# A change to a kernel

A Trainium2 kernel in raw Bass. Each change is traced through the code before it is run; then its result is given, and at the end why.

## The inputs

From the reference program:

~~~python
kernel_name = 'mk_seq_preln_d1_jaxref_r4_e9ffb5'
~~~

The reference program's inputs, by name, type and shape:

~~~text
L0_attn_x: float32 [2, 2048, 256]
L0_attn_Wq: float32 [256, 256]
L0_attn_bq: float32 [256]
L0_attn_Wk: float32 [256, 256]
L0_attn_bk: float32 [256]
L0_attn_Wv: float32 [256, 256]
L0_attn_bv: float32 [256]
L0_attn_Wo: float32 [256, 256]
L0_attn_bo: float32 [256]
L0_attn_decay_params: float32 [16, 2]
L0_attn_mix_weights: float32 [16, 2]
L0_ffn_W1: float32 [1024, 256]
L0_ffn_b1: float32 [1024]
L0_ffn_W2: float32 [256, 1024]
L0_ffn_b2: float32 [256]
~~~

## The kernel

This version passes the check below. Parts that the changes do not touch are left out, as marked.

~~~python
from contextlib import ExitStack
import concourse.bass as bass
from concourse import mybir
F32 = mybir.dt.float32
F16 = mybir.dt.float16
ALU = mybir.AluOpType
ACT = mybir.ActivationFunctionType
AX = mybir.AxisListType
P = 128
BATCH, SEQ, EMBED = 2, 2048, 256
HEADS, HEAD_DIM, DECAYS = 16, 16, 2
FF = 4 * EMBED
EC = EMBED // P
FC = FF // P
BLOCKS = SEQ // P
PAIRS = HEADS // 2
STEPS = BATCH * PAIRS
GROUP = 512
TILES = GROUP // P
GROUPS = BATCH * SEQ // GROUP
HALF = SEQ // 2
LEVELS = (1024, 512, 256, 128)
RAW = len(LEVELS)
ROWS = DECAYS * HEAD_DIM
# ... lines 25 to 27 left out
SCALE = 32.0
W_SCALE = 64.0
# ... lines 30 to 36 left out
def normalize(nc, dve, x, out, stats, mv, rstd, spare, step, sqrt_in, sqrt_out, sqrt_count, last):
# ... lines 38 to 44 left out
    nc.vector.tensor_scalar(rstd[:], mv[:, :, 1], LN_EPS, None, ALU.add).then_inc(sqrt_in, 1)
    dve.wait_ge(sqrt_out, sqrt_count)
    step(nc.vector.reciprocal(rstd[:], rstd[:]))
    for t in range(TILES):
        ins = nc.vector.tensor_scalar(out[:, t], x[:, t], mv[:, t, 0:1], rstd[:, t:t + 1], ALU.subtract, ALU.mult)
    last(ins)
def spread_hat(eng, scr, first, last):
    row = scr["hat_row"][first:last]
    return eng.dma_start(scr["hat"][first:last].rearrange("h p x -> p h x"),
                         row.unsqueeze(0).broadcast_to([P, last - first, 2 * P]))
def for_groups(eng, body):
    with eng.Fori(0, GROUPS // 2 - 1) as i:
        for u in range(2):
            body(2 * i + u, u, 2)
    body(GROUPS - 2, 0, 1)
    body(GROUPS - 1, 1, 0)
class PairBuilder:
    CHUNKS = 2 * (RAW + 1)
    def __init__(self, nc, scr, sb, sem):
        self.nc, self.scr = nc, scr
        self.hi = sb("hi", [P, RAW + 1, SEQ], F16)
        self.lo = sb("lo", [P, RAW + 1, SEQ], F16)
# ... lines 67 to 72 left out
    def load(self, sp, pair):
        half = P // 2
        tables = self.scr["table"].rearrange("(k h s) n x -> k h s n x", k=2, s=2)
        for k, name in enumerate(("q", "k")):
# ... lines 77 to 94 left out
    def factors(self, level, side):
        hs = LEVELS[level]
        part = self.table[:, 2 * HALF - hs:2 * HALF] if side == 0 else self.table[:, 0:hs]
        return lead(part, HALF // hs)
# ... lines 99 to 105 left out
    def w_turned(self):
        return (self.hi[:, 0].rearrange("p (c f) -> p c f", c=EC), self.hi[:, 1].rearrange("p (c e) -> p c e", c=FC))
# ... lines 108 to 111 left out
    def ternary(self):
        return self.hi[:, 2], self.hi[:, 3]
    def sums_home(self):
        home = self.lo[:].rearrange("p l x -> p (l x)").bitcast(F32)
        size = 2 * EC * GROUP
        sums = [home[:, u * size:(u + 1) * size].rearrange("p (c r x) -> p c r x", c=EC, r=2) for u in range(2)]
        return sums, home[:, 2 * size:2 * size + EC * GROUP].rearrange("p (c x) -> p c x", c=EC)
    def below(self):
        return self.hi[:, 4]
    def multiply(self, ops, c):
        level, side = self.at(c)
        ops.tensor_tensor(self.source(c), self.half_view(self.qk[:], level, side),
                          self.factors(level, side), ALU.mult).then_inc(self.decayed_ready, 1)
    def cast(self, act, c, builds):
        level, side = self.at(c)
        if level < RAW:
            act.wait_ge(self.decayed_ready, (self.CHUNKS - 2) * builds + c - 1)
        self.nc.scalar.copy(self.half_view(self.hi[:, level], level, side), self.source(c)).then_inc(self.hi_ready, 1)
    def rest(self, eng, ops, c, builds):
        level, side = self.at(c)
        eng.wait_ge(self.hi_ready, self.CHUNKS * builds + c + 1)
# ... lines 133 to 139 stand in the diff
        def sem(name):
            return ctx.enter_context(nc.semaphore(name))
        wn = sb("wn", [P, 4, EC, EMBED])
        wo_turned = sb("wo_turned", [P, EC, EMBED])
        w_hi = sb("w_hi", [P, 3, EC, EMBED], F16)
        w_lo = sb("w_lo", [P, 3, EC, EMBED], F16)
        bv_all = sb("bv_all", [P, EMBED])
        qbias = sb("qbias", [P, 2])
# ... lines 148 to 158 left out
        x = sb("x_tokens", [P, 2, TILES, EMBED])
        xt_hi = sb("xt_hi", [P, 2, EC, GROUP], F16)
        xt_lo = sb("xt_lo", [P, 2, EC, GROUP], F16)
        q_out = sb("q_out", [P, 2, 2, GROUP])
        k_out = sb("k_out", [P, 2, 2, GROUP])
# ... lines 164 to 168 left out
        turn = ctx.enter_context(nc.psum_tensor("turn", [P, EC, GROUP], F32))
        v_bank = ctx.enter_context(nc.psum_tensor("v_bank", [P, 2, 512], F32))
        qk_bank = ctx.enter_context(nc.psum_tensor("qk_bank", [P, 4, GROUP], F32))
# ... lines 172 to 174 left out
        w_turned, w_taken, w_lo_ready = sem("w_turned"), sem("w_taken"), sem("w_lo_ready")
# ... lines 176 to 189 left out
        HALF_GROUPS = GROUPS // BATCH
# ... lines 191 to 193 left out
        def _(sp):
            def load_x(g, u):
                sp.dma_start(x[:, u], x_groups[g]).then_inc(x_loaded[u], QUADS)
            def store(b, at, kb, g, u, x_after=True):
# ... lines 198 to 205 left out
                for m in range(2):
                    sp.dma_start(scr["k"][b, m, :, bass.ds(at, GROUP)], k_out[:, u, m, :]).then_inc(stored[u], QUADS)
                for m in range(2):
                    sp.dma_start(scr["q"][b, m, :, bass.ds(at, GROUP)], q_out[:, u, m, :]).then_inc(stored[u], QUADS)
# ... lines 210 to 217 left out
            with sp.Fori(0, HALF_GROUPS // 2) as i:
                for u in range(2):
                    g = 2 * i + u
                    store(0, i * (2 * GROUP) + u * GROUP, i * (2 * TILES) + u * TILES, g, u)
# ... lines 222 to 226 left out
            for g in range(HALF_GROUPS, GROUPS):
                u = g % 2
                at = (g - HALF_GROUPS) * GROUP
                store(1, at, at // P, g, u, x_after=g + 3 < GROUPS)
            for u in range(2):
                sp.wait_ge(stored[u], (GROUPS // 2 + 1) * STORES * QUADS)
            sp.wait_ge(hat_spread, QUADS)
        @block.gpsimd
        def _(pool):
# ... lines 236 to 240 left out
            then(nc.gpsimd.memset(ident[:], 0.0))
            nc.gpsimd.affine_select(out=ident[:], in_=ident[:], compare_op=ALU.not_equal, fill=1.0, base=0,
                                    pattern=[[-1, P]], channel_multiplier=1).then_inc(ident_done, 1)
            nc.gpsimd.memset(v_out[:, 0, :, :, HEAD_DIM:ROWS], W_SCALE).then_inc(ones_done, 1)
            nc.gpsimd.memset(v_out[:, 1, :, :, HEAD_DIM:ROWS], W_SCALE).then_inc(ones_done, 1)
            pool.wait_ge(ident_done, 1)
            nc.gpsimd.tensor_copy(keep["ident16"][:], ident[:])
            pool.wait_ge(w_in, 4 * QUADS)
            for fc in range(EC):
                nc.gpsimd.tensor_copy(wo_turned[:, fc].rearrange("p (c d h) -> p c d h", c=EC, d=HEAD_DIM),
                                      wn[:, 3, fc].rearrange("p (c h d) -> p c d h", c=EC, d=HEAD_DIM)).then_inc(wo_ready, 1)
# ... lines 252 to 256 left out
            while n < HALF // 2:
                ins = nc.gpsimd.tensor_tensor(power[:, :, n + 1:2 * n + 1], power[:, :, 1:1 + n],
                                              power[:, :, n:n + 1].broadcast_to([SIDES, DECAYS, n]), ALU.mult)
                down = power[:, :, 2 * HALF - n:2 * HALF]
                ins = nc.gpsimd.tensor_tensor(power[:, :, 2 * HALF - 2 * n:2 * HALF - n], down,
                                              down[:, :, 0:1].broadcast_to([SIDES, DECAYS, n]), ALU.mult)
# ... lines 263 to 266 left out
            nc.gpsimd.tensor_tensor(mixed[:, :, 0], power[:, :, n], mix_h[:], ALU.mult)
            then(nc.gpsimd.tensor_tensor(mixed[:, :, 1], power[:, :, 2 * HALF - n], mix_h[:], ALU.mult))
            nc.gpsimd.tensor_tensor(power[:, :, n + 1:2 * n], power[:, :, 1:n],
                                    mixed[:, :, 0:1].broadcast_to([SIDES, DECAYS, n - 1]), ALU.mult)
            then(nc.gpsimd.tensor_tensor(power[:, :, 2 * HALF - 2 * n:2 * HALF - n], high,
                                         mixed[:, :, 1:2].broadcast_to([SIDES, DECAYS, n]), ALU.mult))
            for part, width in ((low, n + 1), (high, n)):
                nc.gpsimd.tensor_tensor(part, part, mix_h[:].unsqueeze(2).broadcast_to([SIDES, DECAYS, width]), ALU.mult
# ... lines 275 to 279 left out
            for at, n, first in sides:
                nc.gpsimd.tensor_tensor(hat_part[:, at:at + n], power[0:HEADS, 0, first:first + n],
                                        mix_hat[:, 0:1].broadcast_to([HEADS, n]), ALU.mult)
                ins = nc.gpsimd.tensor_tensor(hat[:, at:at + n], power[0:HEADS, 1, first:first + n],
                                              mix_hat[:, 1:2].broadcast_to([HEADS, n]), ALU.mult)
            then(ins)
            nc.gpsimd.tensor_tensor(hat[:, 0:2 * P - 1], hat[:, 0:2 * P - 1], hat_part[:, 0:2 * P - 1],
                                    ALU.add).then_inc(hat_ready, 1)
# ... lines 288 to 290 left out
        def _(dve):
# ... lines 292 to 305 left out
            def x_t_of(g, u):
                dve.wait_ge(xt_act, g + 2)
                dve.wait_ge(qk_done, 4 * g + 4)
                nc.vector.tensor_tensor(xt_lo[:, u], turn[:], xt_hi[:, u], ALU.subtract).then_inc(xt_dve, 1)
# ... lines 310 to 314 left out
            nc.vector.tensor_scalar(mix_h[:], mix_h[:], mix_hm[:, 0:1], None, ALU.subtract).then_inc(mix_diff, 1)
            nc.vector.tensor_scalar(decay_h[:], decay_h[:], 0.01, 0.9999, ALU.max, ALU.min).then_inc(decay_ready, 1)
            nc.vector.tensor_scalar(kbias[:], k_bias_in[:], SCALE, None, ALU.mult)
            nc.vector.tensor_scalar(qbias[:], q_bias_in[:], SCALE, None, ALU.mult).then_inc(bias_ready, 1)
            nc.vector.tensor_scalar(bv_all[:], bv_all[:], W_SCALE, None, ALU.mult)
            dve.wait_ge(mix_exp, 1)
            first(nc.vector.tensor_reduce(mix_hm[:], mix_h[:], AX.X, ALU.add))
            first(nc.vector.reciprocal(mix_hm[:], mix_hm[:]))
            first(nc.vector.tensor_scalar(mix_h[:], mix_h[:], mix_hm[:, 0:1], None, ALU.mult))
# ... lines 324 to 333 stand in the diff
            def product(c):
                if c == 2:
                    dve.wait_ge(builder.qk_in, builder.loaded(0))
                if c >= 4:
                    dve.wait_ge(builder.lo_ready, c - 1)
                builder.multiply(nc.vector, c)
            def rest(c):
                builder.rest(dve, nc.vector, c, 0)
            def body(g, u, more):
                dve.wait_ge(stored[u], STORES * QUADS * (g // 2 + 1))
                for h in range(2):
                    dve.wait_ge(v_done, 2 * g + h + 1)
                    nc.vector.tensor_tensor(
# ... lines 347 to 349 left out
                        .broadcast_to([P, 2, HEADS, HEAD_DIM]), ALU.add).then_inc(v_taken, 1)
# ... lines 351 to 380 left out
        def _(act):
# ... lines 382 to 387 left out
            act.dma_start(bv_all[:], bass.AP(a["bv"].tensor, 0, [[0, P], [1, EMBED]])).then_inc(small_in, QUADS)
            for name, tile in (("bo", keep["bo_all"]), ("b2", keep["b2_all"])):
                act.dma_start(tile[:], bass.AP(a[name].tensor, 0, [[0, P], [1, EMBED]])).then_inc(later_in, QUADS)
            act.dma_start(keep["b1_col"][:], a["b1"].rearrange("(c p) -> p c", p=P),
# ... lines 392 to 395 left out
            def x_t_of(g, u):
                act.wait_ge(turned, g + 2)
                act.wait_ge(qk_done, 4 * g + 4)
                nc.scalar.copy(xt_hi[:, u], turn[:]).then_inc(xt_act, 1)
            act.sem_inc(xt_act, 1)
            act.sem_inc(q_taken, 2)
            act.sem_inc(k_taken, 2)
            root(0)
            act.wait_ge(mix_diff, 1)
            nc.scalar.activation(mix_h[:], mix_h[:], ACT.Exp).then_inc(mix_exp, 1)
# ... lines 406 to 416 stand in the diff
                if more >= 1:
                    x_t_of(g + 1, 1 - u)
                if more >= 2:
                    root(g + 2)
                act.wait_ge(stored[u], STORES * QUADS * (g // 2 + 1))
                for k, (out, bias, taken) in enumerate(((k_out, kbias, k_taken), (q_out, qbias, q_taken))):
                    for m in range(2):
                        act.wait_ge(qk_done, 4 * g + 2 * k + m + 9)
                        nc.scalar.activation(out[:, u, m], qk_bank[:, 2 * k + m], ACT.Identity, bias=bias[:, m:m + 1],
                                             scale=SCALE / W_SCALE).then_inc(taken, 1)
# ... lines 427 to 439 left out
        def _(pe):
            def turn_x(g, u):
# ... lines 442 to 444 left out
                for c in range(EC):
                    for t in range(TILES):
                        last = nc.tensor.transpose(turn[:, c, t * P:(t + 1) * P], x[:, u, t, c * P:(c + 1) * P], ident[:])
                last.then_inc(turned, 1)
            def turn_w(m):
                for ec in range(EC):
                    for fc in range(EC):
                        src = wo_turned if m == 3 else wn[:, m]
                        last = nc.tensor.transpose(qk_bank[:, m, (ec * EC + fc) * P:(ec * EC + fc + 1) * P],
                                                   src[:, fc, ec * P:(ec + 1) * P], ident[:])
                last.then_inc(w_turned, 1)
            pe.sem_inc(turned, 1)
            pe.sem_inc(qk_done, 8)
            pe.wait_ge(ident_done, 1)
            turn_x(0, 0)
            pe.wait_ge(w_in, 4 * QUADS)
            for m in (2, 1, 0, 3):
                if m == 3:
# ... lines 463 to 469 stand in the diff
                pe.wait_ge(v_taken, 2 * g + 2)
                parts = [(c, x_part, w_part) for c in range(EC)
                         for x_part, w_part in ((xt_hi, w_hi), (xt_lo, w_hi), (xt_hi, w_lo))]
                for t in range(TILES):
                    for j, (c, x_part, w_part) in enumerate(parts):
                        last = nc.tensor.matmul(v_bank[:, t // 2, (t % 2) * EMBED:(t % 2 + 1) * EMBED],
                                                x_part[:, u, c, t * P:(t + 1) * P], w_part[:, 2, c],
                                                start=(j == 0), stop=(j == len(parts) - 1), skip_group_check=True)
                    if t % 2:
                        last.then_inc(v_done, 1)
                if more >= 1:
                    turn_x(g + 1, 1 - u)
                for k, (w, m) in enumerate(((1, 0), (1, 1), (0, 0), (0, 1))):
# ... lines 483 to 486 left out
                    for j, (c, x_part, w_part) in enumerate(parts):
                        last = nc.tensor.matmul(qk_bank[:, k], w_part[:, w, c, m * P:(m + 1) * P], x_part[:, u, c],
                                                start=(j == 0), stop=(j == len(parts) - 1))
                    last.then_inc(qk_done, 1)
            for_groups(pe, body)
SLOTS = BLOCKS * 2
UNIT_SLOTS = BLOCKS // 2
UNITS = 4
LEAD = UNIT_SLOTS + 4
RING = 3
# ... lines 497 to 515 left out
    return RING_STEP * o + turn_item(slot, more) + AHEAD_ITEMS + 1
def score_parts(block, side):
    at = block * P
    parts = []
    for level, hs in enumerate(LEVELS):
        mate = (at // hs) ^ 1
        for col in range(mate * hs, (mate + 1) * hs, min(hs, 512)):
            parts.append((level, col, min(hs, 512)))
# ... lines 524 to 530 stand in the diff
        def sb(name, shape, dt=F32):
            return ctx.enter_context(nc.sbuf_tensor(name, shape, dt))
        def sem(name):
            return ctx.enter_context(nc.semaphore(name))
        q_stack = [sb(f"q_stack{h}", [STACK + MAXROWS, 2, RAW + 1, HALF], F16) for h in range(2)]
        k_stack = [sb(f"k_stack{h}", [STACK + MAXROWS, RAW + 1, SEQ], F16) for h in range(2)]
        probs = sb("probs", [P, 4, HALF])
        diag = [sb(f"diag{h}", [P, BLOCKS, P]) for h in range(2)]
# ... lines 539 to 543 left out
        max_rows = sb("max_rows", [MAXROWS * RAW * UNIT_SLOTS, P], F16)
        unit = sb("unit", [P, 1])
        warm = sb("warm", [P, 1])
        ones = sb("ones", [P, P])
        abs_sum = sb("abs_sum", [P, 2])
        cut = sb("cut", [P, 2])
        neg_cut = sb("neg_cut", [P, 2])
        heads_out = sb("heads_out", [P, 2, 512])
        tile = [ctx.enter_context(nc.psum_tensor(f"tile{t}", [P, 2, 512], F32)) for t in range(2)]
        ring = ctx.enter_context(nc.psum_tensor("ring", [P, RING + 1, 512], F32))
# ... lines 554 to 559 stand in the diff
        z = sb("z", [P, TILES, EMBED])
        z_hi = sb("z_hi", [P, EC, GROUP], F16)
        z_lo = sb("z_lo", [P, EC, GROUP], F16)
        hidden = probs[:].rearrange("p b (f x) -> p (b f) x", x=GROUP)
        h_hi = diag[1][:].rearrange("p b x -> p (b x)").bitcast(F16).rearrange("p (f x) -> p f x", f=FC)
        h_lo = builder.qk[:].bitcast(F16).rearrange("p (f x) -> p f x", f=FC)
        result = builder.table[:].rearrange("p (u t e) -> p u t e", u=2, t=TILES)
        p_sums_in = sb("p_sums_in", [P, 2, 2, PART])
# ... lines 568 to 572 left out
        b2_part = sb("b2_part", [P, 2, EMBED], F16)
        b2_rest = sb("b2_rest", [P, EMBED])
        b2_rows = sb("b2_rows", [P, EMBED], F16)
        pick = sb("pick", [P, P], F16)
        attn = ring[:, 0:2].rearrange("p b (t e) -> p (b t) e", e=EMBED)
        turn = ring[:, 0:2]
        down = ring[:, 2:4].rearrange("p b (t e) -> p (b t) e", e=EMBED)
# ... lines 580 to 605 left out
        w_turned, w_taken = sem("ffn_w_turned"), sem("ffn_w_taken")
        LO_ROWS = RAW * UNIT_SLOTS
        CHUNKS = builder.CHUNKS
        PART_DMAS = 3
        w_rows = builder.w_rows()
        ternary, below = builder.ternary(), builder.below()
        w_turns = builder.w_turns()
        def turn_bank(q):
            return ring[:, (TOTAL_BANK + q) % RING]
        sums_loaded = [sem(f"sums_loaded{u}") for u in range(2)]
# ... lines 616 to 621 stand in the diff
        z_hi_ready, z_lo_ready = sem("z_hi_ready"), sem("z_lo_ready")
        up_done, up_taken, h_lo_ready = sem("up_done"), sem("up_taken"), sem("h_lo_ready")
        down_done, result_ready = sem("down_done"), sem("result_ready")
        p_sums_loaded = [sem(f"p_sums_loaded{u}") for u in range(2)]
        p_sums_added, inv_ready, inv_stored = sem("p_sums_added"), sem("inv_ready"), sem("inv_stored")
        inv_in = [sem(f"inv_in{u}") for u in range(2)]
        b2_step, b2_ready = sem("b2_step"), sem("b2_ready")
        LAG = 2
        x_groups = a["x"].rearrange("b s e -> (b s) e").rearrange("(g t p) e -> g p t e", t=TILES, p=P)
        out_groups = out.rearrange("b s e -> (b s) e").rearrange("(g t p) e -> g p t e", t=TILES, p=P)
        out_scr = scr["out"].rearrange("b f (c h) (r q k d) t -> k b f q c r d h t", c=EC, r=2, q=2, k=2)[0]
# ... lines 633 to 646 left out
        def _(sp):
            def load_part(h, k, done, level, count, first, columns):
                row = (2 * k + h) * ROWS
                hi, lo = builder.hi, builder.lo
                for j, part in enumerate((hi, lo, hi) if k else (hi, hi, lo)):
                    src = part[row:row + ROWS, level:level + count, first:first + columns]
# ... lines 653 to 692 left out
            def load_sums(g):
# ... lines 694 to 696 left out
                for c in range(EC):
                    for r in range(2):
                        sp.dma_start(sums_in[u][:, c, r], out_scr[place(g)][c, r]).then_inc(sums_loaded[u], QUADS)
            def load_x(g):
                u = g % 2
                if g >= 2:
                    sp.wait_ge(y_ready, g - 1)
                sp.dma_start(x_in[:, u], x_groups[g]).then_inc(x_loaded[u], QUADS)
# ... lines 705 to 707 left out
            def spread_inverse(g):
                u = g % 2
                if g >= 2:
                    sp.wait_ge(heads_ready, g - 1)
                sp.wait_ge(inv_stored, (g + 1) * QUADS)
                rows = scr["inv"][g].rearrange("(c h j) x -> c h (j x)", c=EC, h=HEADS // EC)
                for c in range(EC):
                    sp.dma_start(inv_all[u][:, c], rows[c].unsqueeze(0).broadcast_to([HEAD_DIM, HEADS // EC, GROUP])
# ... lines 716 to 733 left out
            def step(i, o, more):
# ... lines 735 to 745 left out
                if o == STEPS - 1:
# ... lines 747 to 751 left out
                    for m, (name, chunks) in enumerate((("W1", FC), ("W2", EC))):
# ... lines 753 to 810 left out
            for g in range(GROUPS):
# ... lines 812 to 816 left out
                if g + 4 < GROUPS:
                    load_p_sums(g + 4)
                if g + 3 < GROUPS:
# ... lines 820 to 829 left out
            store_result(GROUPS - 1)
            for u in range(2):
                sp.wait_ge(stored[u], GROUPS // 2 * QUADS)
        @block.gpsimd
        def _(pool):
# ... lines 835 to 838 left out
            def diag_minus_max(h, half, count):
                pool.wait_ge(max_ready, count)
                part = diag[h][:, half * UNIT_SLOTS:(half + 1) * UNIT_SLOTS]
                nc.gpsimd.tensor_tensor(part, part, row_max[:, half].unsqueeze(2).broadcast_to([P, UNIT_SLOTS, P]),
                                        ALU.subtract).then_inc(diag_ready, 1)
            def add_out_bias(g):
                pool.wait_ge(x_loaded[g % 2], QUADS * (g // 2 + 1))
                nc.gpsimd.tensor_tensor(x_in[:, g % 2], x_in[:, g % 2], lead(keep["bo_all"][:], TILES), ALU.add
                                        ).then_inc(x_bias_ready, 1)
            def divide(g):
                u = g % 2
                pool.wait_ge(sums_loaded[u], 2 * EC * QUADS * (g // 2 + 1))
                nc.gpsimd.tensor_tensor(heads[u], sums_in[u][:, :, 0], sums_in[u][:, :, 1], ALU.add
                                        ).then_inc(sums_added, 1)
# ... lines 853 to 858 stand in the diff
                    steps[0] += 1
                    ins.then_inc(b2_step, 1)
                    pool.wait_ge(b2_step, steps[0])
                b2_all = keep["b2_all"]
                nc.gpsimd.memset(pick[:], 0.0)
                nc.gpsimd.memset(b2_rows[:], 0.0)
                then(nc.gpsimd.tensor_copy(b2_part[:, 0], b2_all[:]))
                then(nc.gpsimd.tensor_tensor(b2_rest[:], b2_all[:], b2_part[:, 0], ALU.subtract))
                then(nc.gpsimd.tensor_copy(b2_part[:, 1], b2_rest[:]))
                for part in range(3):
                    then(nc.gpsimd.memset(pick[part * 32:part * 32 + 1], 1.0))
                then(nc.gpsimd.tensor_copy(b2_rows[0:1], b2_part[0:1, 0]))
                then(nc.gpsimd.tensor_copy(b2_rows[32:33], b2_part[32:33, 1]))
                nc.gpsimd.tensor_tensor(b2_rows[64:65], b2_rest[64:65], b2_part[64:65, 1], ALU.subtract
# ... lines 873 to 876 left out
            def step(i, o, more):
                for u in range(1, UNITS + 1 if more else UNITS):
                    for kind, c in (pool_steps[u - 1] if more else ()):
                        if kind == "product":
                            free(c, i + 1)
                            builder.multiply(nc.gpsimd, c)
                        else:
                            builder.rest(pool, nc.gpsimd, c, i + 1)
                    diag_minus_max((u // 2) % 2, u % 2, UNITS * i + u + 1)
                    if not more and u == 1:
# ... lines 887 to 895 stand in the diff
            def cast(c, builds):
                if c == 0:
                    act.wait_ge(qk_in, builder.loaded(builds))
                    for h in range(2):
                        act.wait_ge(raw_in[h], 2 * PART_DMAS * QUADS * builds)
                level, side = builder.at(c)
                if side == 0 and level in (0, 2):
                    for h in range(2):
                        for done in (q_in[h][0][level // 2], q_in[h][1][level // 2], k_in[h][level // 2]):
                            act.wait_ge(done, PART_DMAS * QUADS * builds)
                builder.cast(act, c, builds)
            def root(g):
                act.wait_ge(sqrt_in, g + 1)
                nc.scalar.activation(rstd[:], rstd[:], ACT.Sqrt).then_inc(sqrt_out, 1)
# ... lines 910 to 915 stand in the diff
                nc.scalar.activation(h_hi[:, f], up(f), ACT.Relu, bias=bias)
                nc.scalar.activation(hidden[:, f], up(f), ACT.Relu, bias=bias).then_inc(up_taken, 1)
            act.sem_inc(acc_free, 1)
            for h in range(2):
                act.sem_inc(out_stored[h], QUADS)
            act.wait_ge(unit_ready, 1)
            for h in range(2):
                rows = k_stack[h][STACK:STACK + MAXROWS, 0:RAW].rearrange("p l x -> p (l x)")
                nc.scalar.copy(rows, unit[STACK:STACK + MAXROWS].broadcast_to([MAXROWS, RAW * SEQ])
                               ).then_inc(const_ready, 1)
            def repeat_max(par, count):
                act.wait_ge(max_ready, count)
                nc.scalar.copy(max_repeated[:], row_max[:, par].unsqueeze(1).broadcast_to([P, MAXROWS * RAW, UNIT_SLOTS])
                               ).then_inc(repeated_ready, 1)
            nc.scalar.activation(warm[:], ident[:, 0:1], ACT.Exp)
            repeat_max(0, 1)
            act.sem_inc(exp_done, 2)
            def step(i, o, more):
                def take_unit(u):
                    act.wait_ge(acc_full, UNITS * i + u + 1)
                    act.wait_ge(out_stored[u % 2], QUADS * (2 * i + u // 2 + 1))
                    nc.scalar.copy(heads_out[:, u % 2], acc[:]).then_inc(acc_free, 1)
                for s in range(SLOTS):
                    act.wait_ge(probs_used, SLOTS * o + s + 1)
                    for t in (2 * s, 2 * s + 1):
# ... lines 941 to 944 left out
                        nc.scalar.activation(probs[:, t % 4], tile[t % 2][:].rearrange("p a b -> p (a b)"), ACT.Exp,
                                             scale=1.0 / (SCALE * SCALE * HEAD_DIM ** 0.5)).then_inc(exp_done, 1)
# ... lines 947 to 953 left out
                    if not more and s == SPLIT_SLOT:
                        split_z(0)
                if o == STEPS - 1:
                    take_unit(UNITS - 1)
            for_steps(step)
            for g in range(GROUPS):
                for f in range(FC):
# ... lines 961 to 966 stand in the diff
        def _(dve):
            def ring_bank(n):
                return ring[:, n % RING]
            def max_block(slot, b, i, o=0):
                h, q = b // BLOCKS % 2, b % BLOCKS
                out = part_max[:, b // UNIT_SLOTS % 2, b % UNIT_SLOTS]
                for k in range(ITEMS):
# ... lines 974 to 982 left out
                    nc.vector.tensor_tensor_reduce(out=diag[h][:, q], in0=ring_bank(n)[:, 3 * P:4 * P], in1=mask[h][:],
                                                   scale=1.0, scalar=-3.0e38, op0=ALU.mult, op1=ALU.max,
# ... lines 985 to 990 left out
            def split_max(slot, unit_count, more=True, o=0):
# ... lines 992 to 996 left out
                nc.vector.tensor_scalar(max_rows[:], src, -1.0 / MAXUNIT, None, ALU.mult).then_inc(max_seen, 1)
                dve.wait_ge(max_seen, (unit_count if unit_count is not None else 0) + 1)
                nc.vector.scalar_tensor_tensor(out=max_rows[LO_ROWS:], in0=src[LO_ROWS:], scalar=-1.0 / MAXUNIT,
                                               in1=max_rows[LO_ROWS:], op0=ALU.mult,
                                               op1=ALU.subtract).then_inc(ring_free, 1)
            def invert(g):
                u = g % 2
                dve.wait_ge(p_sums_loaded[u], 2 * QUADS * (g // 2 + 1))
                if g >= 1:
                    dve.wait_ge(inv_stored, QUADS * g)
                nc.vector.tensor_tensor(p_sums[:], p_sums_in[:, u, 0], p_sums_in[:, u, 1], ALU.add).then_inc(p_sums_added, 1)
                dve.wait_ge(p_sums_added, g + 1)
                nc.vector.reciprocal(inv[:], p_sums[:]).then_inc(inv_ready, 1)
            def divide(g):
                u = g % 2
                dve.wait_ge(sums_loaded[u], 2 * EC * QUADS * (g // 2 + 1))
                nc.vector.tensor_tensor(heads[u], sums_in[u][:, :, 0], sums_in[u][:, :, 1], ALU.add
                                        ).then_inc(sums_added, 1)
# ... lines 1015 to 1026 stand in the diff
                ins.then_inc(stats_ready, 1)
            def variance(g):
                dve.wait_ge(stats_ready, g + 1)
                for t in range(TILES):
                    ins = nc.vector.bn_aggr(mv[:, t], stats[:, t])
                ins.then_inc(mv_ready, 1)
                dve.wait_ge(mv_ready, g + 1)
                nc.vector.tensor_scalar(rstd[:], mv[:, :, 1], LN_EPS, None, ALU.add).then_inc(sqrt_in, 1)
            def normal(g):
# ... lines 1036 to 1040 left out
                for t in range(TILES):
                    ins = nc.vector.tensor_scalar(z[:, t], y[:, g % 2, t], mv[:, t, 0:1], rstd[:, t:t + 1],
                                                  ALU.subtract, ALU.mult)
                ins.then_inc(z_ready, 1)
            def rest_z(g):
                dve.wait_ge(z_hi_ready, g + 1)
                nc.vector.tensor_tensor(z_lo[:], turn, z_hi[:], ALU.subtract).then_inc(z_lo_ready, 1)
            def rest_h(g, f):
                dve.wait_ge(up_taken, FC * g + f + 1)
                nc.vector.tensor_tensor(h_lo[:, f], hidden[:, f], h_hi[:, f], ALU.subtract).then_inc(h_lo_ready, 1)
            def add_down(g):
# ... lines 1052 to 1055 left out
                nc.vector.tensor_tensor(result[:, u], down, y[:, u], ALU.add).then_inc(result_ready, 1)
            def sum_weight(m):
                dve.wait_ge(ffn_w_in, 2 * QUADS)
                nc.vector.tensor_reduce(abs_sum[:, m:m + 1], w_rows[m], AX.X, ALU.add,
                                        apply_absolute_value=True).then_inc(sums_ready, 1)
            def cut_weights():
                dve.wait_ge(total_ready, 1)
                nc.vector.tensor_scalar(cut[:], ring[:, TOTAL_BANK, 0:2], 1.0 / (FF * EMBED), Q_EPS, ALU.mult, ALU.add
                                        ).then_inc(cuts_ready, 1)
                dve.wait_ge(cuts_ready, 1)
                nc.vector.tensor_scalar(neg_cut[:], cut[:], -0.5, None, ALU.mult)
                nc.vector.tensor_scalar(cut[:], cut[:], 0.5, None, ALU.mult).then_inc(cuts_ready, 1)
# ... lines 1068 to 1072 left out
            def make_ternary(m):
                dve.wait_ge(below_ready, m + 1)
                nc.vector.scalar_tensor_tensor(out=ternary[m], in0=w_rows[m], scalar=cut[:, m:m + 1], in1=below,
                                               op0=ALU.is_gt, op1=ALU.subtract).then_inc(ternary_ready, 1)
            def take_turn(q):
                dve.wait_ge(w_turned, q + 1)
                nc.vector.tensor_copy(w_turns[q], turn_bank(q)).then_inc(w_taken, 1)
# ... lines 1080 to 1121 left out
            for g in range(GROUPS):
                more = g + 1 < GROUPS
# ... lines 1124 to 1126 left out
                if g + 2 < GROUPS:
                    divide(g + 2)
                rest_h(g, 1)
                if g + 3 < GROUPS:
                    invert(g + 3)
                if more:
                    residual(g + 1)
                rest_h(g, 2)
                if more:
                    variance(g + 1)
                rest_h(g, 3)
                if more:
# ... lines 1139 to 1144 stand in the diff
        @block.tensor
        def _(pe):
            def max_scores(slot, b, ks, i, o=0):
                h, q = b // BLOCKS % 2, b % BLOCKS
                q0 = q * P % HALF
                parts = score_parts(q, None)
                banks = [[parts[0]], [parts[1]], [parts[2]], parts[3:]]
                for k in ks:
# ... lines 1153 to 1162 left out
                    for j, (level, first, width) in enumerate(banks[k]):
                        last = nc.tensor.matmul(ring[:, n % RING, col:col + width],
                                                q_stack[h][0:STACK, q // UNIT_SLOTS, level, q0:q0 + P],
                                                k_stack[h][0:STACK, level, first:first + width],
                                                start=(j == 0), stop=True, skip_group_check=True)
                        if k == ITEMS - 1 and j == 0 and slot >= 0 and slot % BLOCKS == BLOCKS - 1:
                            last.then_inc(stack_free[slot // BLOCKS], 1)
                        col += width
                    last.then_inc(ring_full, 1)
            def turn_max(slot, count, more=True, o=0):
# ... lines 1173 to 1175 left out
                nc.tensor.transpose(ring[0:MAXROWS * LO_ROWS, n % RING, 0:P],
                                    max_repeated[:].rearrange("p r b -> p (r b)"), ident[:]).then_inc(ring_full, 1)
            def scores(t, o):
# ... lines 1179 to 1182 left out
                for level, first, width in score_parts(kb, half):
# ... lines 1184 to 1186 left out
                    if level == RAW:
                        last = nc.tensor.matmul(out, diag[h][:, kb], ident[:], is_transpose=True,
                                                start=bank not in started, stop=True, skip_group_check=True)
                    else:
                        last = nc.tensor.matmul(out, k_stack[h][:, level, kb * P:(kb + 1) * P],
                                                q_stack[h][:, half, level, col:col + width],
                                                start=bank not in started, stop=True, skip_group_check=True)
                    started.add(bank)
                last.then_inc(tile_full, 1)
            def products(j, o):
                u = j // UNIT_SLOTS
                h = u // 2
                for par in range(2):
                    t = 2 * j + par
                    pe.wait_ge(exp_done, EXPS * o + t + 3)
                    for qt in range(2):
                        row = (2 * par + qt) * ROWS
                        last = nc.tensor.matmul(acc[row:row + ROWS], v_ones[h][:, t % BLOCKS],
                                                probs[:, t % 4, qt * 512:(qt + 1) * 512],
                                                start=(j % UNIT_SLOTS == 0), stop=(j % UNIT_SLOTS == UNIT_SLOTS - 1),
                                                skip_group_check=True)
                        if j % UNIT_SLOTS == UNIT_SLOTS - 1 and (par, qt) == (0, 1):
# ... lines 1209 to 1225 stand in the diff
                for c in range(EC):
                    for t in range(TILES):
                        last = nc.tensor.transpose(turn[:, c, t * P:(t + 1) * P], z[:, t, c * P:(c + 1) * P], ident[:])
                last.then_inc(turned, 1)
            def up_product(g, f):
                if f == 0:
                    pe.wait_ge(z_hi_ready, g + 1)
                if g == 0 and f == 0:
                    pe.wait_ge(w_taken, W_TURNS // 2)
                if FC * g + f >= 4:
                    pe.wait_ge(up_taken, FC * g + f - 3)
                for part in (z_hi, z_lo):
                    if f == 0 and part is z_lo:
                        pe.wait_ge(z_lo_ready, g + 1)
                    for c in range(EC):
                        last = nc.tensor.matmul(up(f), w1t[:, c, f * P:(f + 1) * P], part[:, c],
                                                start=(part is z_hi and c == 0), stop=(part is z_lo and c == EC - 1))
                last.then_inc(up_done, 1)
            def down_bias(g):
                if g == 0:
                    pe.wait_ge(b2_ready, 1)
                    pe.wait_ge(w_taken, W_TURNS)
# ... lines 1248 to 1250 left out
                for t in range(TILES):
                    nc.tensor.matmul(down[:, t], pick[:], b2_rows[:], start=(t % 2 == 0), stop=False,
                                     skip_group_check=True)
            def down_product(g, f):
                pe.wait_ge(h_lo_ready, FC * g + f + 1)
                for part in (h_hi, h_lo):
                    for t in range(TILES):
                        last = nc.tensor.matmul(down[:, t], part[:, f, t * P:(t + 1) * P], w2t[:, f], start=False,
                                                stop=(f == FC - 1 and part is h_lo), skip_group_check=True)
                if f == FC - 1:
                    last.then_inc(down_done, 1)
# ... lines 1262 to 1264 left out
            def turn_w(q):
                m = q // 4
                rows = ternary[m].rearrange("p (c e) -> p c e", c=EC if m else FC)
# ... lines 1268 to 1270 left out
                if q >= RING:
                    pe.wait_ge(w_taken, q - RING + 1)
                for j in range(4):
# ... lines 1274 to 1278 left out
                    last = nc.tensor.matmul(turn_bank(q)[:, j * P:(j + 1) * P], src, keep["ident16"][:],
                                            start=(j == 0), stop=True, skip_group_check=True)
                last.then_inc(w_turned, 1)
# ... lines 1282 to 1326 left out
            for g in range(GROUPS):
                more = g + 1 < GROUPS
# ... lines 1329 to 1344 left out
def build(nc, a, out):
    scr = {
        "inv": nc.dram_tensor("inv_scratch", [GROUPS, P, HEADS * GROUP // P], F32).ap(),
        "q": nc.dram_tensor("q_scratch", [BATCH, 2, P, SEQ], F32).ap(),
        "k": nc.dram_tensor("k_scratch", [BATCH, 2, P, SEQ], F32).ap(),
        "v": nc.dram_tensor("v_scratch", [BATCH, HEADS, P, BLOCKS, ROWS], F32).ap(),
        "table": nc.dram_tensor("table_scratch", [SIDES, DECAYS, 2 * HALF], F32).ap(),
        "hat_row": nc.dram_tensor("hat_row_scratch", [HEADS, 2 * P], F32).ap(),
        "hat": nc.dram_tensor("hat_scratch", [HEADS, P, 2 * P], F32).ap(),
        "out": nc.dram_tensor("out_scratch", [BATCH, 2, HEADS, P, GROUP], F32).ap(),
    }
    with ExitStack() as ctx:
# ... lines 1357 to 1363 stand in the diff
                                  lambda name: scores.enter_context(nc.semaphore(name)))
            token_block(nc, a, keep, builder, scr)
            attention_and_ffn_block(nc, a, keep, builder, scr, out)
def kernel(**inputs):
    import numpy as np
    import concourse.bacc as bacc
    from concourse.bass_utils import run_bass_kernel_spmd
    nc = bacc.Bacc("TRN2", target_bir_lowering=False, num_devices=1)
# ... lines 1372 to 1376 left out
    out = nc.dram_tensor("out", (BATCH, SEQ, EMBED), F32, kind="ExternalOutput").ap()
# ... lines 1378 to 1380 left out
~~~

## The check

Each version is built for the chip and then run in the instruction-level simulator with its race detector on. The run must end, and the outputs must be finite and agree with the reference within bounds. A version can fail by a data race, a semaphore race, a deadlock, NaN or inf, wrong values, a read of memory that it has not written, or a refusal by the build. The simulator fills memory that was never written with NaN and refuses most reads of bytes that still belong to an earlier tile.

## Change 1, to the kernel above

~~~diff
--- before.py
+++ after.py
@@ -133,7 +133,7 @@
         ops.tensor_tensor(self.half_view(self.lo[:, level], level, side), self.source(c),
                                      self.half_view(self.hi[:, level], level, side), ALU.subtract).then_inc(self.lo_ready, 1)
 def token_block(nc, a, keep, builder, scr):
-    ident, wot = keep["ident"], keep["wot"]
+    ident, wo_hi, wo_lo = keep["ident"], keep["wo_hi"], keep["wo_lo"]
     with ExitStack() as ctx:
         def sb(name, shape, dt=F32):
             return ctx.enter_context(nc.sbuf_tensor(name, shape, dt))
@@ -324,10 +324,11 @@
             first(nc.vector.tensor_scalar(mix_hat[:], mix_h[0:HEADS], 0.5, None, ALU.mult))
             nc.vector.memset(mix_h[0:HEADS], 1.0).then_inc(mix_ready, 1)
             x_t_of(0, 0)
-            for k, m in enumerate((2, 1, 0)):
+            for k, m in enumerate((2, 1, 0, 3)):
+                hi, lo = (wo_hi[:], wo_lo[:]) if m == 3 else (w_hi[:, m], w_lo[:, m])
                 dve.wait_ge(w_taken, k + 1)
-                nc.vector.scalar_tensor_tensor(out=w_lo[:, m].rearrange("p c f -> p (c f)"), in0=qk_bank[:, m],
-                                               scalar=W_SCALE, in1=w_hi[:, m].rearrange("p c f -> p (c f)"),
+                nc.vector.scalar_tensor_tensor(out=lo.rearrange("p c f -> p (c f)"), in0=qk_bank[:, m],
+                                               scalar=W_SCALE, in1=hi.rearrange("p c f -> p (c f)"),
                                                op0=ALU.mult, op1=ALU.subtract).then_inc(w_lo_ready, 1)
             x_hat_of(1, 1)
             dve.wait_ge(ones_done, 2)
@@ -406,11 +407,9 @@
             x_t_of(0, 0)
             for k, m in enumerate((2, 1, 0, 3)):
                 act.wait_ge(w_turned, k + 1)
-                if m == 3:
-                    nc.scalar.copy(wot[:].rearrange("p c f -> p (c f)"), qk_bank[:, m]).then_inc(w_taken, 1)
-                else:
-                    nc.scalar.activation(w_hi[:, m].rearrange("p c f -> p (c f)"), qk_bank[:, m], ACT.Copy,
-                                         scale=W_SCALE).then_inc(w_taken, 1)
+                out = wo_hi[:] if m == 3 else w_hi[:, m]
+                nc.scalar.activation(out.rearrange("p c f -> p (c f)"), qk_bank[:, m], ACT.Copy,
+                                     scale=W_SCALE).then_inc(w_taken, 1)
             root(1)
             act.wait_ge(bias_ready, 1)
             def body(g, u, more, casts=()):
@@ -463,7 +462,7 @@
                     pe.wait_ge(wo_ready, 2)
                 turn_w(m)
             pe.wait_ge(w_taken, 4)
-            pe.wait_ge(w_lo_ready, 3)
+            pe.wait_ge(w_lo_ready, 4)
             def body(g, u, more):
                 pe.wait_ge(xt_dve, g + 2)
                 pe.wait_ge(xt_act, g + 2)
@@ -524,7 +523,7 @@
     parts.append((RAW, at, P))
     return [p for p in parts if side is None or p[1] // HALF == side]
 def attention_and_ffn_block(nc, a, keep, builder, scr, out):
-    ident, wot = keep["ident"], keep["wot"]
+    ident, wo_hi, wo_lo = keep["ident"], keep["wo_hi"], keep["wo_lo"]
     w1t, w2t = builder.w_turned()
     PART = HEADS * GROUP // P
     with ExitStack() as ctx:
@@ -554,6 +553,8 @@
         acc = ring[:, RING]
         sums_in, early_inv = builder.sums_home()
         heads = [sums_in[u][:, :, 0] for u in range(2)]
+        heads_hi = [sums_in[u][:, :, 1].bitcast(F16)[:, :, 0:GROUP] for u in range(2)]
+        heads_lo = [sums_in[u][:, :, 1].bitcast(F16)[:, :, GROUP:2 * GROUP] for u in range(2)]
         inv_all = [early_inv, sb("inv_next", [P, EC, GROUP])[:]]
         x_in = diag[0][:].rearrange("p b x -> p (b x)").rearrange("p (u t e) -> p u t e", u=2, t=TILES)
         y = builder.decayed[:].rearrange("p u (t e) -> p u t e", t=TILES)
@@ -616,6 +617,7 @@
         x_loaded = [sem(f"x_loaded2_{u}") for u in range(2)]
         stored = [sem(f"out_done{u}") for u in range(2)]
         sums_added, heads_ready, x_bias_ready = sem("sums_added"), sem("heads_ready"), sem("x_bias_ready")
+        heads_hi_ready, heads_lo_ready = sem("heads_hi_ready"), sem("heads_lo_ready")
         attn_done, y_ready, stats_ready, mv_ready = sem("attn_done"), sem("y_ready"), sem("stats_ready"), sem("mv_ready")
         sqrt_in, sqrt_out, rstd_ready = sem("sqrt_in2"), sem("sqrt_out2"), sem("rstd_ready")
         z_ready, turned = sem("z_ready"), sem("turned2")
@@ -853,6 +855,10 @@
                 pool.wait_ge(inv_in[u], EC * QUADS * (g // 2 + 1))
                 pool.wait_ge(sums_added, g + 1)
                 nc.gpsimd.tensor_tensor(heads[u], heads[u], inv_all[u], ALU.mult).then_inc(heads_ready, 1)
+                pool.wait_ge(heads_ready, g + 1)
+                nc.gpsimd.tensor_copy(heads_hi[u], heads[u]).then_inc(heads_hi_ready, 1)
+                pool.wait_ge(heads_hi_ready, g + 1)
+                nc.gpsimd.tensor_tensor(heads_lo[u], heads[u], heads_hi[u], ALU.subtract).then_inc(heads_lo_ready, 1)
             def split_out_bias():
                 steps = [0]
                 def then(ins):
@@ -887,9 +893,10 @@
                         split_out_bias()
                     if not more and u == 2:
                         divide(0)
-                        divide(1)
             for_steps(step)
-            for g in range(GROUPS):
+            add_out_bias(0)
+            divide(1)
+            for g in range(1, GROUPS):
                 add_out_bias(g)
         @block.scalar
         def _(act):
@@ -910,6 +917,10 @@
             def split_z(g):
                 act.wait_ge(turned, g + 1)
                 nc.scalar.copy(z_hi[:], turn[:]).then_inc(z_hi_ready, 1)
+            def split_heads(g):
+                u = g % 2
+                act.wait_ge(heads_ready, g + 1)
+                nc.scalar.copy(heads_hi[u], heads[u]).then_inc(heads_hi_ready, 1)
             def relu(g, f):
                 bias = keep["b1_col"][:, f:f + 1]
                 act.wait_ge(up_done, FC * g + f + 1)
@@ -961,6 +972,8 @@
                     relu(g, f)
                     if f == 3 and g + 1 < GROUPS:
                         root(g + 1)
+                    if f == 4 and g + 2 < GROUPS:
+                        split_heads(g + 2)
                 if g + 1 < GROUPS:
                     split_z(g + 1)
         @block.vector
@@ -1015,12 +1028,17 @@
                 dve.wait_ge(inv_in[u], EC * QUADS * (g // 2 + 1))
                 dve.wait_ge(sums_added, g + 1)
                 nc.vector.tensor_tensor(heads[u], heads[u], inv_all[u], ALU.mult).then_inc(heads_ready, 1)
+            def rest_heads(g):
+                u = g % 2
+                dve.wait_ge(heads_hi_ready, g + 1)
+                nc.vector.tensor_tensor(heads_lo[u], heads[u], heads_hi[u], ALU.subtract).then_inc(heads_lo_ready, 1)
             def residual(g):
                 dve.wait_ge(attn_done, g + 1)
                 dve.wait_ge(x_bias_ready, g + 1)
                 if g >= 2:
                     dve.wait_ge(result_ready, g - 1)
-                nc.vector.tensor_tensor(y[:, g % 2], attn, x_in[:, g % 2], ALU.add).then_inc(y_ready, 1)
+                nc.vector.scalar_tensor_tensor(out=y[:, g % 2], in0=attn, scalar=1.0 / W_SCALE, in1=x_in[:, g % 2],
+                                               op0=ALU.mult, op1=ALU.add).then_inc(y_ready, 1)
                 dve.wait_ge(y_ready, g + 1)
                 for t in range(TILES):
                     ins = nc.vector.bn_stats(stats[:, t], y[:, g % 2, t])
@@ -1139,6 +1157,8 @@
                     normal(g + 1)
                 for f in range(4, FC):
                     rest_h(g, f)
+                    if f == 5 and g + 2 < GROUPS:
+                        rest_heads(g + 2)
                 if more:
                     rest_z(g + 1)
             add_down(GROUPS - 1)
@@ -1209,17 +1229,19 @@
                             last.then_inc(probs_used, 1)
                 last.then_inc(acc_full if j % UNIT_SLOTS == UNIT_SLOTS - 1 else probs_used, 1)
             def attn_product(g):
-                pe.wait_ge(heads_ready, g + 1)
+                pe.wait_ge(heads_lo_ready, g + 1)
                 if g == 0:
                     pe.wait_ge(ring_free, turn_taken(2 * UNIT_SLOTS + TURN_SLOT, False, STEPS - 1))
                 if g == 1:
                     pe.wait_ge(w_taken, W_TURNS)
                 if g >= 1:
                     pe.wait_ge(z_lo_ready, g)
+                parts = [(c, part, w) for c in range(EC)
+                         for part, w in ((heads_hi, wo_hi), (heads_lo, wo_hi), (heads_hi, wo_lo))]
                 for t in range(TILES):
-                    for c in range(EC):
-                        last = nc.tensor.matmul(attn[:, t], heads[g % 2][:, c, t * P:(t + 1) * P], wot[:, c],
-                                                start=(c == 0), stop=(c == EC - 1), skip_group_check=True)
+                    for j, (c, part, w) in enumerate(parts):
+                        last = nc.tensor.matmul(attn[:, t], part[g % 2][:, c, t * P:(t + 1) * P], w[:, c],
+                                                start=(j == 0), stop=(j == len(parts) - 1), skip_group_check=True)
                 last.then_inc(attn_done, 1)
             def turn_z(g):
                 pe.wait_ge(z_ready, g + 1)
@@ -1357,7 +1379,7 @@
         def sb(name, shape, dt=F32):
             return ctx.enter_context(nc.sbuf_tensor(name, shape, dt))
         keep = {"ident": sb("ident", [P, P]), "ident16": sb("ident16", [P, P], F16),
-                "wot": sb("wot", [P, EC, EMBED]), "bo_all": sb("bo_all", [P, EMBED]), "b2_all": sb("b2_all", [P, EMBED]),
+                "wo_hi": sb("wo_hi", [P, EC, EMBED], F16), "wo_lo": sb("wo_lo", [P, EC, EMBED], F16), "bo_all": sb("bo_all", [P, EMBED]), "b2_all": sb("b2_all", [P, EMBED]),
                 "b1_col": sb("b1_col", [P, FC])}
         with ExitStack() as scores:
             builder = PairBuilder(nc, scr, lambda name, shape, dt=F32: scores.enter_context(nc.sbuf_tensor(name, shape, dt)),
~~~

### Trace

1. Hunks in order.
   - token_block and attention_and_ffn_block: `wot` (F32) becomes `wo_hi`, `wo_lo` (F16).
   - Vector weight loop: a fourth trip, m = 3, reads `qk_bank[:, 3]` and writes `wo_lo`. `w_lo_ready` reaches 4.
   - Scalar weight loop: m = 3 becomes a scaled copy into `wo_hi`.
   - Tensor: `w_lo_ready` wait goes 3 to 4.
   - Views `heads_hi`, `heads_lo` over `sums_in[u][:, :, 1]`; semaphores `heads_hi_ready`, `heads_lo_ready`.
   - GpSimd `divide`: two more instructions. `divide(1)` moves out of the last step to after `add_out_bias(0)`.
   - Scalar `split_heads(g + 2)` at f = 4; Vector `rest_heads(g + 2)` at f = 5.
   - `residual`: scaled by 1/64.
   - `attn_product`: six matmuls per tile t, waiting on `heads_lo_ready`.
   - `keep`: new allocations.

2. Space: `wot` took 2 × 256 × 4 = 2048 bytes per partition. The two new tensors take 1024 each, so the total does not grow.

3. Weights. Scalar k = 3 waits `w_turned` 4, writes `wo_hi`, and raises `w_taken` to 4. Vector k = 3 waits `w_taken` 4, then reads bank 3 and `wo_hi`. Are both readers done before the products reuse bank 3? Tensor waits `w_taken` 4 and `w_lo_ready` 4 before `body`. The Vector instruction has one PSUM input and F16 output in SBUF, which is legal. The rearranged rows have 512 elements, as does the bank.

4. Views. `sums_in[u]` is [P, 2, 2, 512] F32; `[:, :, 1]` is [P, 2, 512] with contiguous last dim, hence [P, 2, 1024] as F16. Halves 0:512 and 512:1024 are disjoint, and neither touches r = 0 where `heads` lives. Is r = 1 still needed when overwritten? Its only printed reader is the addition that raises `sums_added`. The multiply waits `sums_added`, and both split instructions come after `heads_ready`.

5. Reload of the same bytes: the guard at the start of `load_sums` is left out. The old `heads` bytes were read by `attn_product`, so a guard on that product covers the new readers too: `heads_lo` is complete before the matmuls, and `heads_hi` is read by the same matmuls. The exact wait is not printed.

6. Arithmetic. Weights carry 64; `residual` multiplies by 1/64 and adds `x_in`. High times high, low times high and high times low give six terms with j = 0 starting. Two t share a bank; the Trainium skill's PSUM page says a starting matmul clears bits of the bank and not data. Tile t = 0 has finished accumulating before t = 1 starts, so the sum stands. `attn` is the only PSUM input of `residual`.

7. Scalar and Vector halves for g = 2. `split_heads(2)` follows `root(1)` at f = 3, which waits `sqrt_in` 2. That is raised by `variance(1)`, after `residual(1)`, which waits `attn_done` 2, which needs `heads_lo_ready` 2. Can Scalar's `heads_hi_ready` increment then meet GpSimd's wait for 2 in `divide(1)`? No: GpSimd's second low half has already completed by then. `rest_heads(2)` raises `heads_lo_ready` after `residual(1)` likewise.

8. The moved `divide(1)`. In the old order GpSimd ran `divide(0)`, `divide(1)`, then `add_out_bias(0)`. Vector's `residual(0)` waits `x_bias_ready` 1, so whatever Vector did later, including `divide(2)` in trip g = 0, came after GpSimd had passed its waits in `divide(1)`. In the new order `add_out_bias(0)` stands before `divide(1)`, and `x_bias_ready` 1 says nothing of `divide(1)`.

9. Does another line restore that order? Vector `divide(2)` in trip g = 0 does: wait `sums_loaded[0]` for the second load, add, increment `sums_added`. The second load reuses buffer 0, so it needs `attn_product(0)`, which needs `heads_lo_ready` 1, that is `divide(0)` only. Vector's `rest_h(0, 1)` and `residual(1)` come after `divide(2)`, so the `attn_done` 2 chain of step 7 arrives too late.

10. Could Tensor run `attn_product(1)` before `up_product(0, 0)`, whose result Vector probably needs first? `up_product(0, 0)` waits only `w_taken` W_TURNS // 2, while `attn_product(1)` waits W_TURNS; the weaker wait would be pointless after the stronger, so the product most likely comes later. Its place is left out. `spread_inverse(2)` waits only `heads_ready` 1. `spread_inverse(3)` waits 2, but it serves group 3, whose `invert(3)` Vector issues after `divide(2)`. `inv_stored` for group 3 cannot precede that, so it does not gate `divide(2)`.

11. Values. `sums_added` stands at 1 after `divide(0)`. GpSimd `divide(1)` adds one and then does `pool.wait_ge(sums_added, g + 1)`, a wait for 2. Vector `divide(2)` also adds one. If Vector's increment lands first, it meets GpSimd's wait for 2 while GpSimd's own addition is unfinished. The same holds for `heads_ready`: GpSimd's new wait for 2 can be met by Vector's multiply of group 2, since that multiply waits `sums_added` 3, which does not wait for GpSimd's multiply.

12. The timing usually favours GpSimd, as `divide(1)` starts long before the feed-forward loop. That gives right values in an actual run but does not order the increment with the wait. Would a deadlock arise instead? `divide(1)` needs its load, the inverse and its own increments; nothing printed makes those wait on it.

13. Weighing. The arithmetic, space, operands and reuse of r = 1 close. The fault that remains is step 11: two engines increment `sums_added` and `heads_ready` with no order between Vector's increment for group 2 and GpSimd's waits for 2, because the bias of group 0 no longer vouches for `divide(1)`. The data hazard on `heads[1]` would follow from that wait being met early, so the semaphore race is met first. Unseen lines of the sync engine or Tensor could still order it; the forecast is a semaphore race.

Verdict before the run: it fails with a semaphore race (chance of passing: 30 in 100).

### Result

The version failed with a semaphore race.

~~~text
SemaphoreRace: DVE (I-12177) increments semaphore 192:sums_added from 2 to 3 and is not ordered after Pool (I-3307)'s wait for it >= 2, which can be met by Pool (I-3304) (incremented it to 2) and also by this update: on hardware the wait may pass after either.
~~~

## Trying a fix

Step 11 found this: DVE's addition for group 2 raises `sums_added` from 2 to 3, unordered after Pool's wait for 2 in `divide(1)`. Vector's `divide` has to wait for Pool's last increment there, `heads_lo_ready` 2; that wait also covers `heads_ready` and `heads_hi_ready`.

~~~diff
--- before.py
+++ after.py
@@ -1024,4 +1024,5 @@
                 u = g % 2
                 dve.wait_ge(sums_loaded[u], 2 * EC * QUADS * (g // 2 + 1))
+                dve.wait_ge(heads_lo_ready, g)
                 nc.vector.tensor_tensor(heads[u], sums_in[u][:, :, 0], sums_in[u][:, :, 1], ALU.add
                                         ).then_inc(sums_added, 1)
~~~

For g = 2 the wait is met only by GpSimd's two low halves, after its waits in `divide(1)`. Later waits count Vector's own `rest_heads(g - 1)`, already issued. No cycle shows: before the change Vector's `residual(0)` already stood behind `divide(1)`. The remaining risk is a second fault in unseen lines, such as the guard in `load_sums`, and rounding bounds; a pass is more likely. Chance of passing: 85 in 100.

The patched version passed the check.

The run confirms that the wait closes the reported race and that no other fault stops the check; the patched version was not run on a chip. It cures the fault, but the wait did not have to be for Pool's last increment. By the rule in the next section, waits for `sums_added` at g before DVE's addition and for `heads_ready` at g before its multiply would give the missing order; that narrower form was not run. For g = 2 the patch gives up the overlap of Vector's `divide(2)` with GpSimd's `divide(1)`; for later g it waits on Vector's own `rest_heads(g - 1)`, more than the fault needs. Putting `add_out_bias(0)` back behind `divide(1)` would undo part of the change.

## Why change 1 failed

An increment that a `wait_ge` did not count is safe when it is ordered after that wait, or after the increments that the wait counted; here it was ordered after neither. The simulator applies this rule, and its message names the missing order after the wait; the lost order comes from the code. Before the change, `x_bias_ready` at 1 vouched for GpSimd's waits in `divide(1)`.

Harm on a chip is unclear and was not run. An early-met wait would leave Pool's multiply unfenced from Pool's own add, both on full-partition operands. The stale reads that the GPSIMD page of the Trainium skill reports are of partitions that a different core wrote; here each core would read partitions that it wrote itself.

The trace in hindsight. Steps 8, 9 and 11 decided it and hold; the message confirms the part of step 11 on `sums_added`.

Step 8 takes it that `residual(0)` stands before `divide(2)` on Vector's queue; that call is in left-out lines. Step 5 and step 9's "it needs `attn_product(0)`" rest on the left-out guard of `load_sums`. Step 10's order of `up_product(0, 0)` and `attn_product(1)` is a guess that admits its place is left out. Step 12's timing, that `divide(1)` starts "long before the feed-forward loop", is not shown by the printed lines either. The result settles the doubt of step 13 for `sums_added`: no unseen line ordered DVE's update.

The second fault of step 11, on `heads_ready`, is not in the message. No printed line of the failing version orders it, but DVE's multiply also waits for `inv_in[0]`, whose load has its place on the sync queue left out, so it stays unconfirmed; the patched version excludes it through the same `heads_lo_ready` wait. Step 13's data hazard on `heads[1]` stays unproven.

To carry over. When work that waits on a semaphore shared by two incrementing engines moves behind a signal on its queue, check whether the other engine relied on that signal to know, before its next increment, that those waits had passed or that the increments they count had landed.
